# A change to a kernel

A Trainium2 kernel in raw Bass. Each change is traced through the code before it is run; then its result is given, and at the end why.

## The kernel

This version passes the check below. Parts that the changes do not touch are left out, as marked.

~~~python
import numpy as np
import concourse.bass as bass
from concourse import mybir
from contextlib import ExitStack
F32 = mybir.dt.float32
F32R = mybir.dt.float32r
BF16 = mybir.dt.bfloat16
F16 = mybir.dt.float16
I32 = mybir.dt.int32
U32 = mybir.dt.uint32
ALU = mybir.AluOpType
ACT = mybir.ActivationFunctionType
AX = mybir.AxisListType.X
P = 128
NB = 8
BT = 512
NT = BT // P
# ... lines 18 to 20 left out
BH = NB // NH2
# ... lines 22 to 33 left out
RB = P + EB
NH, HD = 16, 8
HG = 4
SG = NH // HG
MASKED = -1e30
STEPS = NB * SG
# ... lines 40 to 42 left out
def build(nc, x, ctxT, first, early, c_kv, c_ones, a_w1, a_w2, b_w1, b_w3, b_w2, late, b_b2, c_w, d_fc1, d_fc2, d_scales, out):
    with ExitStack() as ctx:
        def sb(name, shape, dt=F32):
            return ctx.enter_context(nc.sbuf_tensor(name, shape, dt))
        def sem(name):
            return ctx.enter_context(nc.semaphore(name))
# ... lines 49 to 51 left out
        tr_ps = ctx.enter_context(nc.psum_tensor("tr_ps", [P, BT], F32))
        xt_a = nc.dram_tensor("a_tokens", (TH * P, P), F32, kind="Internal").ap()
        xs_a = nc.dram_tensor("a_slots", (GA * BT, P), F32, kind="Internal").ap()
        ys_a = [nc.dram_tensor(f"a_rows{h}", (GA * BT, P), F32, kind="Internal").ap() for h in range(NH2)]
        xt_b = [nc.dram_tensor(f"b_tokens{h}", (TH * P, RB), F32, kind="Internal").ap() for h in range(NH2)]
        ys_b = [nc.dram_tensor(f"b_rows{h}", (GB * BT, P), F32, kind="Internal").ap() for h in range(NH2)]
        brow = nc.dram_tensor("bias_rows", (3, EA * FA + EA * P), BF16, kind="Internal").ap()
        brow2 = nc.dram_tensor("bias_rows2", (3, 2 * EB * P), BF16, kind="Internal").ap()
        k_half = nc.dram_tensor("k_halves", (2, NB * P, BT), F32, kind="Internal").ap()
        k_img = nc.dram_tensor("k_strips", (STEPS * P, BT), F32, kind="Internal").ap()
        v_img = nc.dram_tensor("v_rows", (NB * P, VW), F32, kind="Internal").ap()
        nought = nc.dram_tensor("nought", (P, NT * BT), F32, kind="Internal").ap()
        X = sb("X", [P, NB * BT])
# ... lines 65 to 122 left out
        KDS, KPS, QPS = 3, 3, 4
        kdiag = [part(region1, k, NT * BT, NT, BT) for k in range(KDS)]
        qdiag = [part(region1, KDS + k, NT * BT, NT, BT) for k in range(2)]
# ... lines 126 to 135 left out
        qs = hl
# ... lines 137 to 143 left out
        nmpad = cpad[:, BT:2 * BT].rearrange("p (b h r) -> p b h r", b=NT, h=HG)
# ... lines 145 to 150 left out
        negmax = sb("negmax", [P, 2, NT, HG])
        nm16 = sb("nm16", [P, 2, NT, HG], BF16)
        rden = sb("rden", [P, NT, HG])
        b2b = sb("b2b", [EB, P])
        combT = xnt[0:EB, :]
        BIASW = (AW + 2 * BW + EA * P) // P
        biasr, io128 = zb[:, 0, 0:BIASW], zb[:, 0, BIASW:BIASW + P]
        biasq = zb[:, 0, BIASW + P:3 * BIASW + P].rearrange("p (k w) -> p k w", k=2)
        bias16 = zb[:, 1, 0:2 * BIASW].bitcast(BF16)[:, 0:3 * BIASW].rearrange("p (k w) -> p k w", k=3)
        gates = sb("gates", [P, NH2, 2, TH])
        gap = sb("gap", [P, NH2, TH])
        idx_a = sb("idx_a", [P, NH2, 2, TH], I32)
        idx_b = sb("idx_b", [P, NH2, 2, TH], I32)
        eid_a = sb("eid_a", [P, NH2, GA * NT], I32)
        eid_b = sb("eid_b", [P, NH2, GA * NT], I32)
        idx_sa = sb("idx_sa", [P, GA * NT], I32)
        idx_sb = sb("idx_sb", [P, NH2, GB * NT], I32)
        gsel = sb("gsel", [P, NH2, GB * NT, NG])
        w4 = sb("w4", [P, 3, NT, EG])
        wbs = spread(wide[:, 0, 0, P:P + EB], [RB, TH], [1, EB])
        small = sb("small", [P, 4, GA * NT])
        wtmp = small[:, 2:4].rearrange("p k n -> p (k n)")[:, 0:NT * EG * NG]
        mx8 = raw[:, 1, 0:8 * TH].rearrange("p (t k) -> p t k", t=TH)
        in_first, in_late = sem("in_first"), sem("in_late")
        in_ctx, in_x = [sem(f"in_ctx{k}") for k in range(BH + 1)], [sem(f"in_x{k}") for k in range(BH + 1)]
        in_raw = [sem(f"in_raw{k}") for k in range(4)]
        in_aside = sem("in_aside")
        consts, const_step = sem("consts"), sem("const_step")
        raw_hi, raw_lo = sem("raw_hi"), [sem(f"raw_lo{k}") for k in range(2)]
        bias_split, bias_out, bias_in = sem("bias_split"), sem("bias_out"), sem("bias_in")
        biased = sem("biased")
        logits_a, exp_in, exp_done = sem("logits_a"), sem("exp_in"), sem("exp_done")
        chosen, counted, idx_ready, eid_ready = sem("chosen"), sem("counted"), sem("idx_ready"), sem("eid_ready")
        dve = sem("dve")
        cleared = sem("cleared")
        filled_a = sem("filled_a")
        tab_a, tab_b = sem("tab_a"), [sem(f"tab_b{h}") for h in range(NH2)]
        hots, inv_mm, slots_ready = sem("hots"), sem("inv_mm"), sem("slots_ready")
        w_sel, row_a = sem("w_sel"), sem("row_a")
        var_s, rstd_s, xn_a, nb_ready = sem("var_s"), sem("rstd_s"), sem("xn_a"), sem("nb_ready")
        scat = sem("scat")
        x_ld, x_got = ([sem(f"{n}{k}") for k in range(3)] for n in ("x_ld", "x_got"))
        y_st = [sem(f"y_st{k}") for k in range(2)]
        y_ld = [sem(f"y_ld{k}") for k in range(2)]
        s_xT, s_xh, s_xl = sem("s_xT"), sem("s_xh"), sem("s_xl")
        a_up, a_relu, a_hT, a_hh, a_hl, a_down, a_y = (sem(n) for n in (
            "a_up", "a_relu", "a_hT", "a_hh", "a_hl", "a_down", "a_y"))
        a_yc, b_yc = sem("a_yc"), sem("b_yc")
        a_sum = sem("a_sum")
        b_z1, b_up, b_sg, b_sw, b_hb, b_hT, b_hh, b_hl, b_down, b_y = (sem(n) for n in (
            "b_z1", "b_up", "b_sg", "b_sw", "b_hb", "b_hT", "b_hh", "b_hl", "b_down", "b_y"))
        r_xn, r_fwd, r_xTf, r_logits, r_scores, r_sgm = (sem(n) for n in (
            "r_xn", "r_fwd", "r_xTf", "r_logits", "r_scores", "r_sgm"))
        wts_ready, b2_T, b2_comb, b2_done, b2_sum = (sem(n) for n in ("wts_ready", "b2_T", "b2_comb", "b2_done", "b2_sum"))
        b_sum = sem("b_sum")
# ... lines 206 to 212 stand in the diff
        xT_done, xTh_ready, xTl_ready = sem("xT_done"), sem("xTh_ready"), sem("xTl_ready")
# ... lines 214 to 220 stand in the diff
        dequant, beta_done = sem("dequant"), sem("beta_done")
        d_up, d_hf, d_hh, d_hl, d_down = (sem(n) for n in ("d_up", "d_hf", "d_hh", "d_hl", "d_down"))
        NA, NBT = NH2 * SA, NH2 * SB
        first_a = [h * SA + g * NT for h in range(NH2) for g in range(GA)]
        first_b = [h * SB + g * NT for h in range(NH2) for g in range(GB)]
        QA, QB = len(first_a), len(first_b)
        def group_a(n):
            h, T = divmod(n, SA)
            return h * GA + T // NT, T % NT
        def group_b(m):
            h, T = divmod(m, SB)
            return h * GB + T // NT, T % NT
        def pair_of(group, n):
            g, j = group(n)
            return 2 * g + j // 2, j % 2
        def ends_pair(n, S):
            T = n % S
            return T % 2 == 1 or T == S - 1
        CMB = ((7, 11, 16, 21), (7, 11, 15, 19))
        STT = ((8, 12, 17, 22), (8, 12, 16, 20))
        APP = ((10, 14, 19, 23), (9, 13, 17, 21))
        FWD = ((12, 16, 21, 25), (11, 15, 19, 23))
        LOG = ((13, 17, 22, 26), (12, 16, 20, 24))
        SGM, GRP, MSK, PRE, TOP, POS, WTS, HOT, EID, INV, SLT = (
            (26, 24), (27, 25), (28, 25), (28, 26), (31, 26), (29, 28), (33, 29), (34, 30), (37, 33), (36, 32), (38, 33))
        CH, PAIRS = 4, 8
        ESC = 2
        KVB = (6, 7, 0, 1, 2, 3, 4, 5)
        KAT, VAT = [3 * i + 4 for i in range(NB)], [3 * i + 5 for i in range(NB)]
        B2A, B2B = (0, 2, 4, 6), (1, 3, 5, 7)
        CMB2 = (4, 7, 10, 13)
        def blk(i, p, shift):
            return (i * 2 + (p + shift + NB)) % NB
        def at(stage, i, p, per_block, count):
            return i * (2 * per_block) + ((stage * NB + p) * per_block + count)
        C0 = STAGE_C * NB
        def mm3(dst, wh, wl, xh, xl, start=True, stop=True):
            nc.tensor.matmul(dst, wh, xh, start=start, stop=False)
            nc.tensor.matmul(dst, wh, xl, start=False, stop=False)
            return nc.tensor.matmul(dst, wl, xh, start=False, stop=stop)
        class Chain:
            def __init__(self, eng):
                self.eng, self.base, self.n, self.per = eng, 0, 0, 10 ** 6
            def begin(self, i, p, per_block, start):
                self.per, self.n = per_block, 0
                self.base = i * (2 * per_block) + (start + p * per_block)
            def __call__(self, ins):
                ins.then_inc(dve, 1)
                self.n += 1
                self.eng.wait_ge(dve, self.base + self.n)
            def end(self):
                assert self.n == self.per, (self.n, self.per)
        raw_src = []
        for e in range(EA):
# ... lines 275 to 279 left out
        for src, wh, wl in ((b_w1, bw1h, bw1l), (b_w3, bw3h, bw3l)):
            for q in range(EB // EQ):
                raw_src.append((src[:, q * BT:(q + 1) * BT], wh[:, q * BT:(q + 1) * BT], wl[:, q * BT:(q + 1) * BT]))
# ... lines 283 to 314 left out
        HT = BH * BT
        block = ctx.enter_context(nc.Block())
        @block.sync
        def _(sp):
# ... lines 319 to 322 left out
            def load_raw(k):
# ... lines 324 to 326 left out
                dst = raw_ring[raw_slot(k)][:, 0:raw_src[k][0].shape[1]]
                sp.dma_start(dst if k < NRAW_C else dst.bitcast(I32), raw_src[k][0]).then_inc(in_raw[raw_slot(k)], 16)
            def fill_a(g0, g1):
                src = spread(sg[:, 1, :], [0, (g1 - g0) * NT], [1, P])
                rows = xs_a[g0 * BT:g1 * BT, :]
                sp.dma_start(rows.rearrange("(p j) d -> p j d", p=P), src).then_inc(filled_a, 16)
# ... lines 333 to 358 left out
            sp.dma_start(k_img.rearrange("(n r) c -> n r c", r=4 * HD)[:, 3 * HD:, :],
                         bass.AP(c_ones.tensor, c_ones.offset, [[0, STEPS * HG], [BT, HD], [1, BT]])).then_inc(k_done, 16)
# ... lines 361 to 373 left out
            def store_kv(i):
                b = KVB[i]
                rows = slice(b * P, (b + 1) * P)
                sp.wait_ge(kv_lo, 2 * i + 2)
                sp.dma_start(k_half[0, rows, :], k_hi[i % 2].bitcast(F32)).then_inc(k_st[i % 2], 16)
                sp.dma_start(k_half[1, rows, :], k_lo[i % 2].bitcast(F32)).then_inc(k_st[i % 2], 16)
                sp.dma_start(v_img[rows, :], v_out).then_inc(v_st, 16)
            def lay_k(i):
                b = KVB[i]
                sp.wait_ge(k_st[i % 2], 32 * (i // 2 + 1))
                for r in range(3):
                    dst = k_img[b * SG * P:(b + 1) * SG * P, :].rearrange("(n r) c -> n r c", r=4 * HD)
                    src = k_half[r // 2, b * P:(b + 1) * P, :].rearrange("(n r) c -> n r c", r=HD)
                    sp.dma_start(dst[:, r * HD:(r + 1) * HD, :], src).then_inc(k_done, 16)
            def load_kd(s):
# ... lines 389 to 391 left out
                for h in range(HG):
                    sp.dma_start(kdiag[k][32 * h:32 * h + 32, :, h * P:(h + 1) * P].bitcast(F32),
                                 k_img[s * P + 32 * h:s * P + 32 * h + 32, :].rearrange("r (b c) -> r b c", b=NT)).then_inc(kd_ld[k], 16)
            def load_kp(s):
                if s >= KPS:
                    sp.wait_ge(c_s2, NT * (s - KPS + 1))
                sp.dma_start(kp[s % KPS].bitcast(F32), k_img[s * P:(s + 1) * P, :]).then_inc(kp_ld[s % KPS], 16)
            def load_tail():
                sp.wait_ge(b_sum, NB - 1)
                sp.dma_start(scales[:], d_scales.rearrange("p (k n) -> p k n", k=2)).then_inc(in_aside, 16)
                load_raw(NRAW_C)
                load_raw(NRAW_C + 1)
            def load_v(b):
                if b >= 2:
                    sp.wait_ge(c_pv, NT * SG * (b - 1))
                sp.dma_start(vals[:, b % 2, 0:VW], v_img[b * P:(b + 1) * P, :]).then_inc(v_ld[b % 2], 16)
            def store_rows(q):
                if q < QA:
                    sp.wait_ge(a_y, 2 * q + 2)
                    h, g = divmod(q, GA)
                    dst = ys_a[h][g * BT:(g + 1) * BT, :]
                else:
                    sp.wait_ge(b_y, 2 * (q - QA) + 2)
                    h, g = divmod(q - QA, GB)
                    dst = ys_b[h][g * BT:(g + 1) * BT, :]
                sp.dma_start(dst.rearrange("(p j) d -> p (j d)", j=NT), yo[:, q % 2, :]).then_inc(y_st[q % 2], 16)
            sp.wait_ge(slots_ready, 1)
            for i in (2, 3):
                load_ctx(i)
            sp.wait_ge(filled_a, 80)
            sp.dma_start(wkv, c_kv).then_inc(in_late, 16)
            nraw = NRAW_A + 2
            for q in range(QA + QB):
                if GA <= q + 2 < QA:
                    load_slots(q + 2)
                store_rows(q)
                for i in range(NB):
                    if 4 * q < VAT[i] + 2 <= 4 * q + 4:
                        store_kv(i)
                        if i + 4 < NB:
                            load_ctx(i + 4)
                        if i:
                            lay_k(i - 1)
                if q == GA - 3:
                    lay_k(NB - 1)
                if q == QA + 1:
                    for k in range(KDS + 2):
                        sp.dma_start(region1[:, k * NT * BT:(k + 1) * NT * BT].bitcast(F32), nought).then_inc(diag_clear, 16)
                if q == QA + GB:
                    sp.wait_ge(diag_clear, 16 * (KDS + 2))
                    sp.wait_ge(k_done, 16 + 48 * NB)
                    for k in range(3):
                        load_kd(k)
                        load_kp(k)
                while nraw < NRAW_B and split_step(nraw - 2) < 4 * q + 4:
                    load_raw(nraw)
                    nraw += 1
                if q == QA + GB + 3:
                    sp.wait_ge(slots_ready, 3)
                    load_raw(NRAW_B)
            sp.wait_ge(w_sel, QB)
            sp.wait_ge(b_up, NBT)
# ... lines 454 to 468 stand in the diff
                    load_kp(tau + 2)
                if tau % SG == 2 and 2 <= tau // SG + 1 < NB:
                    load_v(tau // SG + 1)
                if tau == 18:
                    load_tail()
            for b in range(NB):
                sp.wait_ge(x_updated, STAGE_D * NB + 2 + b)
                sp.dma_start(out[b * BT:(b + 1) * BT, :].rearrange("(t p) d -> p t d", p=P),
                             X[:, b * BT:(b + 1) * BT].rearrange("p (t d) -> p t d", t=NT)).then_inc(stored, 16)
            sp.wait_ge(stored, 16 * NB)
        @block.gpsimd
        def _(pool):
            g = nc.gpsimd
            n = 0
            def step(ins):
                nonlocal n
                ins.then_inc(const_step, 1)
                n += 1
                pool.wait_ge(const_step, n)
            g.memset(mhalf[:], -0.5)
            step(g.memset(ident[:], 0.0))
            step(g.affine_select(out=ident[:], in_=ident[:], compare_op=ALU.not_equal, fill=1.0, base=0,
                                 pattern=[[-1, P]], channel_multiplier=1))
            step(g.memset(lower[:], 1.0))
            step(g.memset(upper[:], 1.0))
            step(g.affine_select(out=lower[:], in_=lower[:], compare_op=ALU.is_gt, fill=0.0, base=0,
                                 pattern=[[1, EA], [-1, EA]], channel_multiplier=0))
            step(g.affine_select(out=upper[:], in_=upper[:], compare_op=ALU.is_ge, fill=0.0, base=0,
                                 pattern=[[-1, EA], [1, EA]], channel_multiplier=0))
            g.memset(ones16[:], 1.0)
            step(g.memset(before16[:], 1.0))
            step(g.affine_select(out=before16[:], in_=before16[:], compare_op=ALU.is_gt, fill=0.0, base=0,
                                 pattern=[[1, P]], channel_multiplier=-1))
            g.memset(veps[:], 1.0).then_inc(consts, 1)
            g.memset(brows[:].bitcast(F32), 0.0).then_inc(cleared, 1)
            step(g.memset(reset[:], 1.0))
            g.memset(reset[:].rearrange("p (t e) -> p t e", e=EB)[:, :, 0:1], 0.0)
            step(g.memset(maskq[:], 0.0))
            step(g.affine_select(out=maskq[:], in_=maskq[:], compare_op=ALU.is_gt, fill=MASKED, base=0,
                                 pattern=[[-1, P]], channel_multiplier=1))
            g.memset(maskq[0:1, 0:1], 0.0).then_inc(consts, 1)
            def power(b, count):
                t0 = (b % BH) * NT
                pool.wait_ge(var_s, count)
                g.tensor_tensor(rstds[:, t0:t0 + NT], vepss[:, t0:t0 + NT], mhalf[:, 0, :], ALU.pow).then_inc(rstd_s, 1)
            def split_low(k):
                _, wh, wl = raw_src[k]
                pool.wait_ge(raw_hi, k + 1)
                g.tensor_tensor(wl, raw_view(k), wh.bitcast(F32), ALU.subtract).then_inc(raw_lo[lo_engine(k)], 1)
            def scatter_a(b, lo=0, hi=2 * NT):
                i = b % BH
                if b == BH and lo == 0:
                    pool.wait_ge(idx_ready, 2)
                    pool.wait_ge(filled_a, 64)
# ... lines 523 to 528 left out
            def gather_slots(q):
# ... lines 530 to 540 left out
                for j in range(tiles_of(q)):
                    if q < GA:
                        src, rows, w = xt_a, idx_sa[:, q * NT + j:q * NT + j + 1], P
                    else:
                        h, gq = divmod(q - QA, GB)
                        src, rows, w = xt_b[h], idx_sb[:, h, gq * NT + j:gq * NT + j + 1], RB
                    g.indirect_dma_start(xr[:, q % 3, j * RB:j * RB + w], None, src,
                                         bass.IndirectOffsetOnAxis(ap=rows.bitcast(U32), axis=0)).then_inc(x_got[q % 3], 16)
            def gather(ys, idx, b):
                h, i = divmod(b, BH)
                for j in range(NT):
                    for k in range(2):
                        t = i * NT + j
                        g.indirect_dma_start(yg[:, b % 2, k, j * P:(j + 1) * P], None, ys[h],
                                             bass.IndirectOffsetOnAxis(ap=idx[:, h, k, t:t + 1].bitcast(U32), axis=0)
                                             ).then_inc(y_ld[b % 2], 16)
# ... lines 557 to 565 left out
            def gather_b(b, lo=0, hi=2 * NT):
# ... lines 567 to 570 left out
                for jk in range(lo, hi):
                    j, k = divmod(jk, 2)
                    t = i * NT + j
                    g.indirect_dma_start(yg[:, b % 2, k, j * P:(j + 1) * P], None, ys_b[h],
                                         bass.IndirectOffsetOnAxis(ap=idx_b[:, h, k, t:t + 1].bitcast(U32), axis=0)
                                         ).then_inc(y_ld[b % 2], 16)
# ... lines 577 to 606 left out
            gather_slots(7)
            scatter_a(6, 0, 4)
            gather_slots(8)
            scatter_a(6, 4, 8)
            gather_slots(9)
            scatter_a(7)
            gather_a(0)
            gather_a(1)
            power(0, NB + 1)
            gather_a(2)
            power(1, NB + 2)
            gather_a(3)
            power(2, NB + 3)
            power(3, NB + 4)
            for q in range(QA, QA + 3):
                gather_slots(q)
            gather_a(4)
            gather_slots(QA + 3)
            gather_a(5)
            power(4, NB + 5)
            gather_slots(QA + 4)
            gather_a(6)
            power(5, NB + 6)
            gather_slots(QA + 5)
            gather_a(7)
            power(6, NB + 7)
            gather_slots(QA + 6)
            power(7, NB + 8)
            for q in range(QA + 7, QA + GB):
                gather_slots(q)
            for q in range(QA + GB, QA + GB + 3):
                gather_slots(q)
            rows_b_landed(0)
            gather_b(0)
            gather_b(1)
            gather_slots(QA + GB + 3)
            gather_b(2)
            gather_slots(QA + GB + 4)
            gather_b(3)
            for q in range(QA + GB + 5, QA + QB):
                gather_slots(q)
            pool.wait_ge(a_down, NA)
            g.memset(flat(place).bitcast(F32), 0.0).then_inc(c_sel, 1)
            pool.wait_ge(c_sel, 1)
            heads = ident[:].rearrange("p (h d) -> p h d", d=HD)
            for which, copies in enumerate(((0, 2), (1,))):
                rows = place[:, which].rearrange("p g (j r) -> p (g j) r", j=HG)
                for r in copies:
                    g.tensor_copy(rows[:, :, r * HD:(r + 1) * HD], heads).then_inc(c_sel, 1)
            pool.wait_ge(var_ready, 1)
            g.tensor_tensor(rstd[:], veps[:], mhalf[:], ALU.pow).then_inc(rstd_ready, 1)
            pool.wait_ge(w_sel, QB)
            g.memset(vals[:, :, VW:], 0.0).then_inc(c_sel, 1)
            def mask_keys(s, b):
# ... lines 661 to 671 stand in the diff
                b = (tau + 7) // SG
                if tau % SG == 1 and 1 <= b <= NB:
                    pool.wait_ge(var_ready, C0 + b + 1)
                    g.tensor_tensor(rstd[:], veps[:], mhalf[:], ALU.pow).then_inc(rstd_ready, 1)
                    pool.wait_ge(rstd_ready, C0 + b + 1)
                if -4 <= tau < 12:
                    if tau == -4:
                        rows_b_landed(1)
                    i = (tau + 4) % SG
                    gather_b(BH + (tau + 4) // SG, 2 * i, 2 * i + 2)
            def rstd_step(stage, i, p):
                pool.wait_ge(var_ready, at(stage, i, p, 1, 2))
                g.tensor_tensor(rstd[:], veps[:], mhalf[:], ALU.pow).then_inc(rstd_ready, 1)
            with pool.Fori(0, NB // 2) as i:
                for p in range(2):
                    rstd_step(STAGE_D, i, p)
        def ln_stats(eng, link, off):
            for t in range(NT):
                ins = nc.vector.bn_stats(st[:, t, :], X[:, bass.ds(off + t * P, P)])
            link(ins)
            nc.vector.memset(carry[:], 0.0)
            for t in range(NT):
                ins = nc.vector.bn_aggr(mv[:, t, :], st[:, t, :])
            link(ins)
            link(nc.vector.tensor_scalar_add(veps[:, 0, :], mv[:, :, 1], EPS))
            nc.vector.scalar_tensor_tensor(veps[:, 1, :], veps[:, 0, :], EPS, mv[:, :, 1],
                                           op0=ALU.mult, op1=ALU.add).then_inc(var_ready, 1)
        def ln_apply(off, twice=0):
            for t in range(NT):
                ins = nc.vector.tensor_scalar(xnt[:, t * P:(t + 1) * P], X[:, bass.ds(off + t * P, P)],
                                              mv[:, t, 0:1], rstd[:, twice, t:t + 1], ALU.subtract, ALU.mult)
            ins.then_inc(xn_ready, 1)
        def write_back(eng, stage, i, p):
            eng.wait_ge(back_done, at(stage, i, p, 1, 1))
            xs = X[:, bass.ds(blk(i, p, -1) * BT, BT)]
            nc.vector.tensor_tensor(xs, xs, tr_ps[:], ALU.add).then_inc(x_updated, 1)
            eng.wait_ge(x_updated, at(stage, i, p, 1, 1))
        def apply_next(eng, stage, i, p, twice=0):
            eng.wait_ge(rstd_ready, at(stage, i, p, 1, 2))
            ln_apply(blk(i, p, 1) * BT, twice)
        def low_next(eng, stage, i, p):
            eng.wait_ge(xTh_ready, at(stage, i, p, 1, 2))
            nc.vector.tensor_tensor(xTl[:, 1 - p, :], tr_ps[:], xTh[:, 1 - p, :].bitcast(F32),
                                    ALU.subtract).then_inc(xTl_ready, 1)
        def high_next(eng, stage, i, p):
            eng.wait_ge(xT_done, at(stage, i, p, 1, 2))
            nc.scalar.activation(xTh[:, 1 - p, :], tr_ps[:], ACT.Copy).then_inc(xTh_ready, 1)
        @block.vector
        def _(eng):
            v = nc.vector
            link = Chain(eng)
            eng.sem_inc(x_updated, 1)
            eng.sem_inc(acc_ready, 1)
            eng.sem_inc(d_hl, 2)
# ... lines 726 to 742 left out
            def rank_of(vals, T, E, r1, r2, dst):
# ... lines 744 to 752 left out
                link(v.tensor_reduce(dst, a1, AX, ALU.add))
# ... lines 754 to 810 left out
            def inverted(part, n, dst):
                eng.wait_ge(inv_mm, CH * (part + 1))
                v.tensor_copy(dst, cb_ps[:, 2 * P:2 * P + n]).then_inc(slots_ready, 1)
# ... lines 814 to 858 left out
            def apply_rows(b, dst, pitch):
                for t in range(NT):
                    tt = (b % BH) * NT + t
                    ins = v.tensor_scalar(dst[:, t * pitch:t * pitch + P], X[:, b * BT + t * P:b * BT + (t + 1) * P],
# ... lines 863 to 869 left out
            def shifts(b, n=1):
                t0 = (b % BH) * NT
                tiles = slice(t0, t0 + n * NT)
# ... lines 873 to 902 left out
            def combine_a(b):
                h, i = divmod(b, BH)
                eng.wait_ge(y_ld[b % 2], 16 * 2 * NT * (b // 2 + 1))
# ... lines 906 to 915 left out
            def combine_b(b):
                eng.wait_ge(y_ld[b % 2], 16 * 2 * NT * (NB // 2 + b // 2 + 1))
# ... lines 918 to 1000 left out
            def rows_out(q, j, pair, copied, count, done):
# ... lines 1002 to 1004 left out
                dst = yo[:, q % 2, (j - odd) * P:(j + 1) * P].rearrange("p (t d) -> p t d", t=odd + 1)
                v.tensor_tensor(dst, dst, yv[:, 0:odd + 1, 0, :], ALU.add).then_inc(done, 1)
# ... lines 1007 to 1043 left out
            for n in range(NA):
# ... lines 1045 to 1052 left out
                if h == 0:
# ... lines 1054 to 1071 left out
                    for i in range(NB):
# ... lines 1073 to 1075 left out
                        if T == VAT[i] + 1:
# ... lines 1077 to 1079 left out
                            dst = v_out.rearrange("p (n d) -> p n d", d=HD + 1)[:, :, 0:HD]
                            v.tensor_copy(dst, cb_ps[:].rearrange("p (n d) -> p n d", d=HD)).then_inc(kv_lo, 1)
# ... lines 1082 to 1090 left out
            def gate_b(m):
# ... lines 1092 to 1098 left out
                for e in range(ESC, EG):
                    es = slice(e * P, (e + 1) * P)
                    ins = v.scalar_tensor_tensor(zb[:, m % 2, es], hid_ps[1 + m % 2][:, es], w4[:, (QA + q) % 3, j, e:e + 1],
                                                 sg[:, m % 2, es], op0=ALU.mult, op1=ALU.mult)
                ins.then_inc(b_hb, 1)
            def low_b(m):
                eng.wait_ge(b_hh, m + 1)
                if m >= 2:
                    eng.wait_ge(b_down, m - 1)
                v.tensor_tensor(hl[:, m % 2, :], hid_ps[3][:], hh[:, m % 2, :].bitcast(F32), ALU.subtract).then_inc(b_hl, 1)
            def out_b(m):
                q, j = group_b(m)
                if ends_pair(m, SB):
                    rows_out(QA + q, j, pair_of(group_b, m)[0], b_yc, pair_of(group_b, m)[0] + 1, b_y)
            eng.wait_ge(a_down, NA)
            x_low(QA)
            gate_b(0)
            for m in range(NBT):
                h, T = divmod(m, SB)
                if m + 1 == SB:
                    x_low(QA + GB)
                if m + 1 < NBT:
                    gate_b(m + 1)
                low_b(m)
                if m:
                    out_b(m - 1)
                q, j = group_b(m)
                if j == 0 and q + 1 < QB and q + 1 != GB:
                    x_low(QA + q + 1)
                if T in B2B:
                    add_b2(h * BH + B2B.index(T))
                if h == 0:
                    background(1, T)
                else:
                    if T in CMB2:
                        combine_b(CMB2.index(T))
                    if T == 16:
                        ln_stats(eng, link, 0)
                    if T == 19:
                        eng.wait_ge(rstd_ready, 1)
                        ln_apply(0)
                    if T == 22:
                        split_low(NRAW_B)
            out_b(NBT - 1)
            def max_of(s, b):
                eng.wait_ge(c_s1, NT * s + b + 1)
                if b == 0 and s >= 2:
                    eng.wait_ge(c_nm, s - 1)
                v.tensor_reduce(negmax[:, s % 2, b, :], hid_ps[b % 2][:].rearrange("p (i k) -> p i k", i=HG), AX, ALU.max,
                                negate=True).then_inc(c_max, 1)
            def split_max(s):
                eng.wait_ge(c_max, NT * s + NT)
                if s:
                    eng.wait_ge(c_nmt, s)
                link(v.tensor_copy(nm16[:, s % 2], negmax[:, s % 2]))
                v.tensor_copy(nmpad[:, :, :, 3 * HD], nm16[:, s % 2])
                v.tensor_tensor(nmpad[:, :, :, 3 * HD + 1], negmax[:, s % 2], nm16[:, s % 2], ALU.subtract).then_inc(c_nm, 1)
# ... lines 1156 to 1162 stand in the diff
                if s:
                    eng.wait_ge(c_norm, s)
                rows = tr_ps[:].rearrange("p (b i r) -> p b i r", b=NT, i=HG)
                link(v.reciprocal(rden[:], rows[:, :, :, HD]))
                dst = spread(att[:, (s // SG) % 2, (s % SG) * HG * HD:], [P, NT], [HD, HG], [1, HD])
                v.tensor_tensor(dst, rows[:, :, :, 0:HD], spread(rden[:], [HG, NT], [1, HG], [0, HD]),
                                ALU.mult).then_inc(c_norm, 1)
            eng.wait_ge(b_up, NBT)
            eng.wait_ge(b_down, NBT)
            link(v.memset(cpad[:, BT:2 * BT], 0.0))
            eng.wait_ge(xTh_ready, C0 + 1)
            v.tensor_tensor(xTl[:, 0, :], tr_ps[:], xTh[:, 0, :].bitcast(F32), ALU.subtract).then_inc(xTl_ready, 1)
            eng.wait_ge(bv_done, 1)
            v.tensor_tensor(bo, bo, y_ps[0][:, 0:1], ALU.add).then_inc(bv_done, 1)
            for tau in range(-5, STEPS + 3):
                if 0 <= tau + 2 < STEPS:
                    max_of(tau + 2, 0)
                if 0 <= tau + 1 < STEPS:
                    shift_queries(tau + 1)
                if 0 <= tau + 2 < STEPS:
                    max_of(tau + 2, 1)
                if 0 <= tau + 2 < STEPS:
                    max_of(tau + 2, 2)
                if 0 <= tau - 1 < STEPS:
                    normalise(tau - 1)
                if 0 <= tau + 2 < STEPS:
                    max_of(tau + 2, 3)
                    split_max(tau + 2)
                if tau % SG == 0:
                    b = tau // SG + 2
                    if 1 <= b <= NB:
                        ln_stats(eng, link, (b % NB) * BT)
                if tau % SG == 1:
                    b = (tau - 5) // SG
                    if 0 <= b < NB:
                        eng.wait_ge(c_ah, b + 1)
                        v.tensor_tensor(al, tr_ps[:], ah.bitcast(F32), ALU.subtract).then_inc(c_al, 1)
                    b = (tau + 7) // SG
                    if 1 <= b < NB:
                        eng.wait_ge(rstd_ready, C0 + b + 1)
                        ln_apply(b * BT)
                if tau % SG == 2:
                    b = (tau + 6) // SG
                    if 1 <= b < NB:
                        eng.wait_ge(xTh_ready, C0 + b + 1)
                        v.tensor_tensor(xTl[:, b % 2, :], tr_ps[:], xTh[:, b % 2, :].bitcast(F32),
                                        ALU.subtract).then_inc(xTl_ready, 1)
                    b = tau // SG + BH
                    if BH <= b < NB:
                        combine_b(b)
                if tau % SG == 3:
                    b = (tau - 7) // SG
                    if 0 <= b < NB - 1:
                        eng.wait_ge(back_done, C0 + b + 2)
                        xs = X[:, b * BT:(b + 1) * BT]
# ... lines 1218 to 1269 left out
        def _(eng):
# ... lines 1271 to 1327 left out
            def rows_half(q, j, pair, down, count, copied):
# ... lines 1329 to 1333 left out
                dst = yo[:, q % 2, (j - odd) * P:(j + 1) * P].rearrange("p (t d) -> p t d", t=odd + 1)
                a.activation(dst, yv[:, 0:odd + 1, 1, :], ACT.Copy).then_inc(copied, 1)
# ... lines 1336 to 1393 left out
            def gate(m):
# ... lines 1395 to 1401 left out
                for e in range(ESC):
                    es = slice(e * P, (e + 1) * P)
# ... lines 1404 to 1446 left out
            def weights(s, b):
                eng.wait_ge(c_s2, NT * s + b + 1)
# ... lines 1449 to 1451 left out
            for tau in range(-5, STEPS + 3):
                if 0 <= tau < STEPS:
                    weights(tau, 0)
                    weights(tau, 1)
                if 0 <= tau - 1 < STEPS:
# ... lines 1457 to 1460 left out
                if 0 <= tau + 4 < STEPS:
                    eng.wait_ge(c_plq, tau + 5)
                    if tau >= 0:
                        eng.wait_ge(c_qs, tau + 1)
                    a.activation(qp[(tau + 4) % QPS], cb_ps[:], ACT.Copy).then_inc(c_qp, 1)
                if 0 <= tau < STEPS:
# ... lines 1467 to 1504 left out
        def _(eng):
# ... lines 1506 to 1516 left out
            def logits(h):
                for k in range(TH):
# ... lines 1519 to 1523 left out
                    src = ctx2 if h else X[:, HT:]
                    ins = t.matmul(y_ps[h][:, c:c + EA], src[:, k * P:(k + 1) * P], wga[:], start=True, stop=True)
# ... lines 1526 to 1563 left out
            def up_a(n):
# ... lines 1565 to 1571 left out
                e, z, js = ex_a[q][j], hid_ps[n % 2][:], slice(j * P, (j + 1) * P)
# ... lines 1573 to 1576 left out
            def turn_a(n):
# ... lines 1578 to 1580 left out
                for c in range(CA):
                    cs = slice(c * P, (c + 1) * P)
                    ins = t.transpose(hid_ps[2 + n % 2][:, cs], zb[:, n % 2, cs], ident[:])
                ins.then_inc(a_hT, 1)
            def down_a(n):
# ... lines 1586 to 1591 left out
                for c in range(CA):
                    cs = slice(c * P, (c + 1) * P)
# ... lines 1594 to 1598 left out
            def background(h, T):
                for i in range(BH):
                    b = h * BH + i
                    if T == FWD[h][i]:
# ... lines 1603 to 1611 left out
                        for k in range(NT):
                            ks = slice(k * P, (k + 1) * P)
# ... lines 1614 to 1636 left out
            for n in range(NA):
# ... lines 1638 to 1648 left out
                for i in range(NB if h == 0 else 0):
# ... lines 1650 to 1659 left out
                    if T == VAT[i]:
                        eng.wait_ge(kv_lo, 2 * i + 1)
                        for k in range(NT):
                            ks = slice(k * P, (k + 1) * P)
# ... lines 1664 to 1670 left out
            def up_b(m):
# ... lines 1672 to 1678 left out
                e, js, r = ex_b[q][j], slice(j * P, (j + 1) * P), (QA + q) % 2
# ... lines 1680 to 1691 left out
            def turn_b(m):
# ... lines 1693 to 1695 left out
                for e in range(EG):
                    es = slice(e * P, (e + 1) * P)
                    ins = t.transpose(hid_ps[3][:, es], zb[:, m % 2, es], ident[:])
                ins.then_inc(b_hT, 1)
            def down_b(m):
# ... lines 1701 to 1709 left out
                for e in range(EG):
                    es = slice(e * P, (e + 1) * P)
# ... lines 1712 to 1716 left out
            eng.wait_ge(raw_lo[0], lo_count(NRAW_B - 1))
            eng.wait_ge(a_relu, NA)
            eng.wait_ge(a_hl, NA)
            slots_T(QA)
            up_b(0)
            for m in range(NBT):
                h, T = divmod(m, SB)
                if m + 1 == SB:
                    slots_T(QA + GB)
                if m + 1 < NBT:
                    up_b(m + 1)
                turn_b(m)
                if m:
                    down_b(m - 1)
                q, j = group_b(m)
                if j == 0 and q + 1 < QB and q + 1 != GB:
                    slots_T(QA + q + 1)
                if T in B2A:
                    i = B2A.index(T)
                    b = h * BH + i
                    eng.wait_ge(wts_ready, h + 1)
                    if i:
                        eng.wait_ge(b2_sum, b)
                    else:
                        eng.wait_ge(slots_ready, h + 2)
                    for k in range(NT):
                        ks = slice(k * P, (k + 1) * P)
                        ins = t.transpose(cb_ps[0:EB, ks], wide[:, i, k, P:P + EB], ident[:])
                    ins.then_inc(b2_T, 1)
                if T in B2B:
                    b = h * BH + B2B.index(T)
                    eng.wait_ge(b2_comb, b + 1)
                    for k in range(NT):
                        ks = slice(k * P, (k + 1) * P)
                        ins = t.matmul(cb_ps[:, ks], combT[:, ks], b2b[:], start=True, stop=True)
                    ins.then_inc(b2_done, 1)
                if h == 0:
                    background(1, T)
            down_b(NBT - 1)
            eng.wait_ge(xn_ready, C0 + 1)
            eng.wait_ge(s_xl, QA + QB)
            fwd()
            def place_heads(s):
                g = s % SG
                t.matmul(cb_ps[:], place[:, 0, g, :], headh, start=True, stop=False)
                t.matmul(cb_ps[:], place[:, 1, g, :], headl, start=False, stop=True).then_inc(c_plq, 1)
            def scores(s, b):
                if b == 0:
                    eng.wait_ge(c_qp, s + 1)
                    eng.wait_ge(kd_ld[s % KDS], 64 * (s // KDS + 1))
                if NT * s + b >= 2:
                    eng.wait_ge(c_max, NT * s + b - 1)
                t.matmul(hid_ps[b % 2][:], ident16[:], spread(maskq[:], [0, HG], [1, P]), start=True, stop=False)
                t.matmul(hid_ps[b % 2][:], qp[s % QPS][:, b * P:(b + 1) * P], kdiag[s % KDS][:, b, :],
# ... lines 1771 to 1777 stand in the diff
                s2 = hid_ps[2 + b % 2]
                t.matmul(s2[:], kp[s % KPS][:, b * P:(b + 1) * P], qdiag[s % 2][:, b, :], start=True, stop=True).then_inc(c_s2, 1)
            def weigh_values(s, b):
                eng.wait_ge(c_mask, NT * s + b + 1)
                if b == 0:
                    if s:
                        eng.wait_ge(c_osb, s)
                    if s % SG == 0:
                        eng.wait_ge(v_ld[(s // SG) % 2], 16 * (s // SG // 2 + 1))
                for h in range(HG):
                    c = (b * NH + (s % SG) * HG + h) * (HD + 1)
                    ins = t.matmul(y_ps[0][32 * h:32 * h + 32, b * P:(b + 1) * P], vals[:, (s // SG) % 2, c:c + 32],
                                   prob[b][:, h * P:(h + 1) * P], start=True, stop=True)
                ins.then_inc(c_pv, 1)
            def last_block_use(tau):
                if tau % SG == 1 and 0 <= (tau - 5) // SG < NB:
                    eng.wait_ge(c_al, (tau - 5) // SG + 1)
                if tau % SG == 2 and 1 <= (tau + 6) // SG < NB:
                    eng.wait_ge(xTl_ready, C0 + (tau + 6) // SG + 1)
                if tau % SG == 3 and 0 <= (tau - 7) // SG < NB - 1:
                    eng.wait_ge(x_updated, C0 + (tau - 7) // SG + 2)
            eng.wait_ge(raw_lo[0], lo_count(NRAW_B))
            eng.wait_ge(c_sel, 5)
            eng.wait_ge(xTl_ready, C0 + 1)
            eng.wait_ge(b_y, 2 * QB)
            t.matmul(y_ps[0][:, 0:1], raw[:, raw_slot(NRAW_B), P:2 * P], bv, start=True, stop=True).then_inc(bv_done, 1)
            for tau in range(-5, STEPS + 3):
                if 0 <= tau + 2 < STEPS:
                    scores(tau + 2, 0)
                if 0 <= tau < STEPS:
                    scores_T(tau, 0)
                if 0 <= tau - 1 < STEPS:
                    weigh_values(tau - 1, 2)
                if 0 <= tau + 1 < STEPS:
                    eng.wait_ge(c_nm, tau + 2)
                    if tau - 2 >= 0:
                        eng.wait_ge(c_norm, tau - 1)
                    last_block_use(tau - 1)
                    for b in range(NT):
                        ins = t.transpose(tr_ps[:, b * P:(b + 1) * P], nmpad[:, b].rearrange("p h r -> p (h r)"), ident[:])
                    ins.then_inc(c_nmt, 1)
                if 0 <= tau + 2 < STEPS:
                    scores(tau + 2, 1)
                if 0 <= tau < STEPS:
                    scores_T(tau, 1)
                if 0 <= tau - 1 < STEPS:
                    weigh_values(tau - 1, 3)
                if 0 <= tau + 4 < STEPS:
                    if tau >= -3:
                        eng.wait_ge(c_qp, tau + 4)
                    if tau % SG == 0:
                        eng.wait_ge(c_ql, tau // SG + 2)
                    if tau == 26:
                        eng.wait_ge(dequant, 4)
                    place_heads(tau + 4)
                if 0 <= tau + 2 < STEPS:
                    scores(tau + 2, 2)
                if 0 <= tau < STEPS:
                    scores_T(tau, 2)
                    weigh_values(tau, 0)
                if 0 <= tau - 1 < STEPS:
                    eng.wait_ge(c_osb, tau)
                    eng.wait_ge(c_qs, min(tau + 2, STEPS))
                    if tau + 1 >= STEPS:
# ... lines 1842 to 1846 left out
                if 0 <= tau + 2 < STEPS:
                    scores(tau + 2, 3)
                if 0 <= tau < STEPS:
                    scores_T(tau, 3)
                    weigh_values(tau, 1)
                if tau % SG == 1:
                    b = (tau - 5) // SG
                    if 0 <= b < NB:
                        eng.wait_ge(c_norm, min(tau, STEPS))
# ... lines 1856 to 1858 left out
                if tau == 25:
                    eng.wait_ge(c_qp, tau + 5)
# ... lines 1861 to 1864 left out
                if tau % SG == 2:
# ... lines 1866 to 1874 left out
                    if 0 <= b < NB:
                        eng.wait_ge(c_al, b + 1)
                        if tau + 5 <= STEPS:
                            eng.wait_ge(c_ql, min((tau + 4) // SG, NB))
                        mm3(y_ps[1][:], wch[:, 1, :], wcl[:, 1, :], ah, al).then_inc(c_wo, 1)
                if tau % SG == 3:
# ... lines 1881 to 1886 left out
                    if 0 <= b < NB:
# ... lines 1888 to 1890 left out
                        if b:
                            eng.wait_ge(c_plq, SG * b)
# ... lines 1893 to 1960 left out
~~~

## The check

Each version is built for the chip and then run in the instruction-level simulator with its race detector on. The run must end, and the outputs must be finite and agree with the reference within bounds. A version can fail by a data race, a semaphore race, a deadlock, NaN or inf, wrong values, a read of memory that it has not written, or a refusal by the build. The simulator fills memory that was never written with NaN and refuses most reads of bytes that still belong to an earlier tile.

## Change 1, to the kernel above

~~~diff
--- before.py
+++ after.py
@@ -206,7 +206,6 @@
         diag_clear = sem("diag_clear")
         kv_mm, kv_hi, kv_lo, v_st, k_done = (sem(n) for n in ("kv_mm", "kv_hi", "kv_lo", "v_st", "k_done"))
         k_st = [sem(f"k_st{k}") for k in range(2)]
-        q_ld = [sem(f"q_ld{k}") for k in range(2)]
         kd_ld, kp_ld = ([sem(f"{n}{k}") for k in range(3)] for n in ("kd_ld", "kp_ld"))
         v_ld = [sem(f"v_ld{k}") for k in range(2)]
         var_ready, rstd_ready, xn_ready = sem("var_ready"), sem("rstd_ready"), sem("xn_ready")
@@ -214,7 +213,7 @@
         acc_ready, back_done, x_updated = sem("acc_ready"), sem("back_done"), sem("x_updated")
         stored = sem("stored")
         c_pq, c_qh, c_ql, c_sel, bv_done = (sem(n) for n in ("c_pq", "c_qh", "c_ql", "c_sel", "bv_done"))
-        c_plq, c_qp, c_mask = (sem(n) for n in ("c_plq", "c_qp", "c_mask"))
+        c_plq, c_qp, c_qd, c_mask = (sem(n) for n in ("c_plq", "c_qp", "c_qd", "c_mask"))
         c_s1, c_max, c_nm, c_nmt, c_qs = (sem(n) for n in ("c_s1", "c_max", "c_nm", "c_nmt", "c_qs"))
         c_s2, c_exp, c_pv, c_osb, c_rows, c_norm = (sem(n) for n in ("c_s2", "c_exp", "c_pv", "c_osb", "c_rows", "c_norm"))
         c_ot, c_ah, c_al, c_wo = (sem(n) for n in ("c_ot", "c_ah", "c_al", "c_wo"))
@@ -454,15 +453,6 @@
             load_v(0)
             load_v(1)
             for tau in range(-2, STEPS):
-                if 0 <= tau + 1 < STEPS:
-                    s = tau + 1
-                    sp.wait_ge(c_qs, s + 1)
-                    if s >= 2:
-                        sp.wait_ge(c_s2, NT * (s - 1))
-                    for h in range(HG):
-                        rows = slice(32 * h, 32 * h + 32)
-                        sp.dma_start(qdiag[s % 2][rows, :, h * P:(h + 1) * P].bitcast(F32),
-                                     qs[rows, s % 2, :].bitcast(F32).rearrange("p (b k) -> p b k", b=NT)).then_inc(q_ld[s % 2], 16)
                 if KDS <= tau + 4 < STEPS:
                     load_kd(tau + 4)
                 if KPS <= tau + 2 < STEPS:
@@ -661,11 +651,24 @@
                 pool.wait_ge(c_exp, NT * s + b + 1)
                 g.affine_select(out=prob[b], in_=prob[b], compare_op=ALU.is_gt, fill=0.0, base=1,
                                 pattern=[[0, HG], [P, P]], channel_multiplier=-(P + 1)).then_inc(c_mask, 1)
+            def strips(dst, src):
+                for h in range(HG):
+                    rows = slice(32 * h, 32 * h + 32)
+                    ins = g.tensor_copy(dst[rows, :, h * P:(h + 1) * P], src[rows, :].rearrange("p (b k) -> p b k", b=NT))
+                return ins
             pool.wait_ge(c_sel, 5)
             pool.wait_ge(rstd_ready, 1)
             for tau in range(-5, STEPS):
                 if tau >= 0:
                     mask_keys(tau, 0)
+                if 0 <= tau + 1 < STEPS:
+                    if tau >= 0:
+                        pool.wait_ge(c_mask, NT * tau + 1)
+                    pool.wait_ge(c_qs, tau + 2)
+                    if tau >= 1:
+                        pool.wait_ge(c_s2, NT * tau)
+                    strips(qdiag[(tau + 1) % 2], qs[:, (tau + 1) % 2, :]).then_inc(c_qd, 1)
+                    pool.wait_ge(c_qd, tau + 2)
                 if tau >= 0:
                     for b in range(1, NT):
                         mask_keys(tau, b)
@@ -1156,7 +1159,7 @@
             def shift_queries(s):
                 eng.wait_ge(c_nmt, s + 1)
                 if s >= 2:
-                    eng.wait_ge(q_ld[s % 2], 64 * (s // 2))
+                    eng.wait_ge(c_qd, s - 1)
                 v.tensor_tensor(qs[:, s % 2, :], qp[s % QPS].bitcast(F32), tr_ps[:], ALU.add).then_inc(c_qs, 1)
             def normalise(s):
                 eng.wait_ge(c_rows, s + 1)
@@ -1771,7 +1774,7 @@
                          start=False, stop=True).then_inc(c_s1, 1)
             def scores_T(s, b):
                 if b == 0:
-                    eng.wait_ge(q_ld[s % 2], 64 * (s // 2 + 1))
+                    eng.wait_ge(c_qd, s + 1)
                     eng.wait_ge(kp_ld[s % KPS], 16 * (s // KPS + 1))
                 if NT * s + b >= 2:
                     eng.wait_ge(c_exp, NT * s + b - 1)
~~~

### Trace

1. The hunks, in order.
 - Semaphores `q_ld[0..1]` go and `c_qd` comes.
 - The sync loop loses its waits on `c_qs` and `c_s2` and the four DMAs per step from `qs` to `qdiag`.
 - Pool gains `strips`: four `tensor_copy` per step, waits on `c_mask`, `c_qs`, `c_s2`, one increment of `c_qd` and a wait on it.
 - `shift_queries` waits on `c_qd >= s - 1`.
 - `scores_T` waits on `c_qd >= s + 1`.
 - No new buffer and no PSUM bank is involved.

2. Operands of the copy. `dst[rows, :, h * P:(h + 1) * P]` is 32 partitions starting at 0, 32, 64 or 96, by 4 by 128. `src[rows, :].rearrange("p (b k) -> p b k", b=NT)` is 32 by 4 by 128 from `qs[:, slot, :]`, on the same partitions. Both are SBUF: DMAs accessed both, and the Trainium skill (PSUM) says DMA cannot reach PSUM. So the bar on Pool touching PSUM is not met. Each core stays in its own partitions, and later dims step within a row.

3. Dtype. The old DMA cast both sides with `.bitcast(F32)`, so both are a 4-byte type other than F32, most likely F32R. Is a Pool write without the cast legal? `split_low` writes `wl` from Pool without a cast while reading `wh.bitcast(F32)`, and Pool's `tensor_copy` fills `place`, which its memset had to cast. An uncast F32R input to a Pool copy has no printed twin. The values were already written by Vector in that type, so a same-type copy should not alter them. This leaves a small builder question open and no visible fault.

4. Counts of `c_qd`. At tau = -1, s = 0: the increment makes 1 and Pool waits for `tau + 2` = 1. At tau = 9, s = 10: value 11, wait 11. At tau = 30, s = 31: value 32, wait 32; tau = 31 has no copy. `scores_T(s, 0)` asks s + 1, so 1, 11 and 32, each met exactly by copy s. Pool is the only incrementer, so no other increment can satisfy a wait.

5. Only the last of four copies increments. Does copy 3's increment cover copies 0 to 2? The Trainium skill (GPSIMD) says an instruction completes when all eight cores are done, idle cores sending a dummy request, and each core proceeds to instruction N+1 after its share of N. Cores 0 and 1 therefore signal for copy 3 only after their share of copy 0. The four copies read and write disjoint partitions, so the stale-read warning about different cores does not apply between them.

6. Read before write on `qs`. Copy s waits `c_qs >= tau + 2` = s + 1, and `shift_queries(s)` raises `c_qs` to s + 1. For s = 0 this is 1; for s = 31 it is 32. Closed.

7. Reuse of `qs`. `shift_queries(s)` overwrites slot s % 2, last read by copy s - 2, which left `c_qd` = s - 1. The wait asks s - 1: for s = 2 it asks 1, for s = 31 it asks 30. Closed by `eng.wait_ge(c_qd, s - 1)`.

8. Reuse of `qdiag`. Copy s overwrites the slot read by `scores_T(s - 2, 0..3)`, whose last increment gives `c_s2` = 4(s - 1). Pool waits `NT * tau` = 4(s - 1): at tau = 1, s = 2, it asks 4. For s = 0 and 1 no previous reader exists, and `if tau >= 1` skips both. Closed.

9. The zeros. SP clears all five parts of `region1` with `nought`, including both `qdiag` parts, and waits `diag_clear` before `load_kd`. The old fill was also on SP, while Pool has no wait on `diag_clear`. Could copy 0 race the clearing DMA? The chain is: SP waits `diag_clear >= 16 * (KDS + 2)`, issues `load_kd(0)`, PE's `scores(0, 0)` waits `kd_ld[0] >= 64`, then `c_s1`, Vector's `c_max` and `c_nm`, PE's `c_nmt`, Vector's `c_qs`, Pool. Every link is a semaphore wait, so both the clear and the zeros read by PE are ordered. Closed.

10. Waits lost on SP. `load_kp(s)` has its own wait `NT * (s - KPS + 1)`; at tau = 18, s = 20, it asks 72, the same `c_s2` value as the removed `NT * (s - 1)` with s = 19. It stands before `load_tail()`, which also keeps its `b_sum` wait. By step 4, `c_s2 >= 72` also implies copy 17, hence `c_qs` 18, so Vector has passed `combine_b(7)` at tau = 14. PE's earlier read of the raw slot for `bv` lies before all of this too. `load_v` waits on `c_pv`. The guard inside `load_kd` (lines 389 to 391) and that of `load_raw` (324 to 326) are left out; the body of `load_kd` uses a name `k` that those lines must set.

11. Deadlock on Pool's queue. In iteration tau Pool does mask(tau, 0), copy tau + 1, then masks 1 to 3. Mask(tau, 0) needs `c_exp` of `scores_T(tau, 0)`, which needs copy tau from the previous iteration. Copy tau + 1 needs `shift_queries(tau + 1)`, in Vector's iteration tau, behind `c_nmt` = tau + 2. PE makes that after `scores_T(tau, 0)` and `weigh_values(tau - 1, 2)`; the latter needs mask(tau - 1, 2), issued by Pool in iteration tau - 1. `shift_queries(tau + 1)` itself needs copy tau - 1. No link needs a later Pool instruction.

12. The other PE waits on masks. `weigh_values(tau, 0)` needs `c_mask` = 4 tau + 1, before the copy. `weigh_values(tau, 1)` needs mask(tau, 1), after the copy, but stands after PE's `c_nmt` transposes of the same iteration. PE's `c_qs` wait of `min(tau + 2, STEPS)` stands between and is met by Vector without a later Pool instruction. The added wait `c_mask >= NT * tau + 1` is met by mask(tau, 0) just issued.

13. Vector's waits on Pool. At tau = 1 Vector waits `rstd_ready` for b = 2; Pool makes it after copy 2, whose `shift_queries(2)` stands earlier in that Vector iteration. At tau = -3 no copy stands in the way. The gathers for block 4 run at tau = -4 to -1, the last behind copy 0, which needs Vector's tau = -1; `combine_b(4)` waits only at Vector's tau = 2. For blocks 5, 6 and 7 the gathers end at tau = 3, 7 and 11, before the combines at 6, 10 and 14. No cycle.

14. Values. `qdiag[s % 2]` receives the same strips at the same columns as the DMA wrote, and off-diagonal bytes stay zero. The last copy, s = 31, is read by `scores_T(31)`, so later users of `hl` behind that chain are ordered after Pool's read.

15. Weighing. No fault is found on any traced path. The riskiest new access is Pool's first write into `qdiag` after the clearing DMA; it is closed by `pool.wait_ge(c_qs, tau + 2)` through `kd_ld` and `diag_clear`. What remains is the uncast input dtype of the copy and the unseen guards. The forecast is that it passes.

Verdict before the run: it passes the check (chance of passing: 88 in 100).

### Result

The version failed with a data race.

~~~text
RaceCondition: Serialization hazard (Pool instruction with Q7 core 2 reading SBUF partitions 32-47 then Pool instruction with Q7 core 0 reading SBUF partitions 32-47): the earlier instruction completes at semaphore $157 >= 864 and engine Pool has only waited for $157 >= 768 when the current instruction issues; two Q7 cores both reading, or both writing, the same 16 SBUF partitions at the same time can corrupt data and hang the Pool engine (seen on trn2 hardware). Make the Pool engine wait for the earlier instruction's completion before it issues the current one.
Earlier instruction:
I-1490 :  PL DMACopy out=[dt.float32@yg_set+768:[[2048, 128], [1, 128]]] in=[dt.float32@b_rows1_set:[[128, 4608], [1, 128]], dt.uint32@idx_b_set+50:[[64, 128], [1, 1]], R[Pool_last_index_1488]] queue=qPoolDynamic mode=Copy oob_is_err=True cce_op=AluOpType.bypass single_packet=False ant_dge_precooked=False  update:S[y_ld0]+=16
Current instruction:
I-1493 :  PL TensorCopy out=[dt.float32r@region1_set+530560:[[16384, 32], [512, 4], [1, 128]]] in=[dt.float32r@hl_set+32768:[[1024, 32], [1, 512]]] 
~~~

## Trying a fix

The Pool copy of `strips` with `h` = 1 (`hl_set+32768`, partition 32) runs while a gather may still read its index column. Cores are counted from the operand's start partition, so core 0 reads partitions 32-47 for the copy, and core 2 reads them for the full-height gather. `idx_b_set+50` is h = 1, k = 1, t = 2: block 4, `jk` = 5, issued at tau = -2. Its `y_ld[0]` total is 768 + 6 * 16 = 864; Pool holds only 768 at copy 0, tau = -1. The new `strips(...)` line sets this off. Every copy through tau = 12 follows such a gather. A repair can wait on `y_ld` for the gathers issued through tau - 1. Placed before `strips`, it lets the masks go ahead.

~~~diff
--- before.py
+++ after.py
@@ -668,4 +668,7 @@
                     if tau >= 1:
                         pool.wait_ge(c_s2, NT * tau)
+                    if tau <= 12:
+                        k, i = divmod(tau + 3, SG)
+                        pool.wait_ge(y_ld[(BH + k) % 2], 16 * 2 * NT * (NB // 2 + (BH + k) // 2) + 32 * (i + 1))
                     strips(qdiag[(tau + 1) % 2], qs[:, (tau + 1) % 2, :]).then_inc(c_qd, 1)
                     pool.wait_ge(c_qd, tau + 2)
~~~

The wait asks 864 at tau = -1, 896 at 0, 800 on `y_ld[1]` at 1 and 1024 at 12, exactly the gathers already issued; later increments of the same semaphore come from Pool after the wait. Masks are covered by `c_mask`, `rstd` by `rstd_ready`, and `c_qd` protects what follows. The gathers need nothing after the wait, so no cycle arises. Left are earlier Pool accesses, such as `gather_b(3)`, covered only through other engines' waits. Chance of passing: 85 in 100.

The patched version passed the check.

The pass confirms that waiting for the issued gathers cures the fault, though the patched version was not run on a chip. It gives up the overlap of a copy with gathers still in flight, for the strip from partition 0 too. "It lets the masks go ahead" is true of mask 0 alone: masks 1 to 3 of the iteration stand behind the wait. The pass does not show on which other engines' waits the safety of `gather_b(3)` rests.

## Why change 1 failed

The deciding rule comes from the message: two Q7 cores must not both read, or both write, the same 16 partitions at once, and a copy's cores are counted from its start partition. In the passing kernel SP moved the strips by DMA, so Pool ran no copy starting at partition 32 there. The hazard is real on trn2, where by the message it can corrupt data and hang the Pool engine.

The trace in hindsight. Step 2 went wrong: "Each core stays in its own partitions" assumes the 16k map for every operand. With `rows = slice(32 * h, 32 * h + 32)` that holds for h = 0 only.

Step 5 nearly had it, letting cores 0 and 1 serve the strips, but compared the four copies only with each other. It did not ask which Pool instruction without a wait stood in front of them. The printed loop shows it: `gather_b(BH + (tau + 4) // SG, 2 * i, 2 * i + 2)` ends iteration -2, and the next iteration's copies have no `y_ld` wait.

Step 13 listed these gathers but looked only for a cycle. Steps 4 and 12 took `c_qd >= tau + 2` and `c_mask >= NT * tau + 1` as counts to check. Those waits keep the loop's masks and copies apart, and `rstd_ready` guards the `rstd` step; the gathers are the neighbour in the loop left without such a wait. The counts in steps 4, 7, 8 and 10 hold. Step 15's list of what remains, the uncast dtype and the unseen guards, is therefore incomplete: the gathers that Pool had not waited for belong on it. Its choice of the first write into `qdiag` as the riskiest new access was wrong too: the access that failed is the read of `qs` from partition 32.

To carry over. When a change gives Pool a compute instruction whose operand starts at a partition other than 0, list the Pool instructions before and after it, indirect DMAs included. Where a different Q7 core reads the same 16 partitions in both instructions, or writes them in both, check that Pool waits for the completion of the earlier one before it issues the later one. A read and a write of the same bytes by different cores need that wait as well.
